# Two normalised attention layers followed by gated and shared expert layers

A Trainium2 kernel in raw Bass, and a series of changes to it. Each change is traced through the code, then its result is given.

Both attention layers run over eight batches, four head groups per batch and sixteen units per group, with the tensor, scalar and vector engines each walking the same unit order in its own program. In most units the tensor engine issues a `score_max` product two groups ahead, a `score` product, and a `weigh` product that lags behind; the vector engine takes the maxima, the scalar engine the exponentials, and in layer 1 the gpsimd engine and the vector engine apply a penalty. `banks[0:5]` are split into the rings `mxb` and `scb`, while `m0` is shared by turns of maxima and contexts, by the next batch's projections and by gate work, placed at units named in the tables `SPARE`, `SCALAR_NEXT` and `VECTOR_NEXT`. Counting semaphores order every hand-over, and `spare_last` holds the count due before the next write of `m0`. The sync engine spills the split q and k parts, stacks them and loads the shift rows, and later phases project the contexts and run the experts.

## The inputs

The reference program's inputs, by name, type and shape:

~~~text
L0_attn_x: float32 [8, 512, 128]
L0_attn_Wqkv: float32 [128, 384]
L0_attn_bqkv: float32 [384]
L0_attn_Wout: float32 [128, 128]
L0_attn_bout: float32 [128]
L0_ffn_gate_w: float32 [8, 128]
L0_ffn_gate_b: float32 [8]
L0_ffn_expert_w: float32 [8, 128, 128]
L0_ffn_expert_b: float32 [8, 128]
L1_attn_Wq: float32 [128, 128]
L1_attn_bq: float32 [128]
L1_attn_Wk: float32 [128, 128]
L1_attn_bk: float32 [128]
L1_attn_Wv: float32 [128, 128]
L1_attn_bv: float32 [128]
L1_attn_Wg: float32 [128, 1]
L1_attn_bg: float32 [1]
L1_ffn_shared_up: float32 [1, 128, 512]
L1_ffn_shared_down: float32 [1, 512, 128]
L1_ffn_routed_up: float32 [8, 128, 512]
L1_ffn_routed_down: float32 [8, 512, 128]
L1_ffn_router_w: float32 [128, 8]
~~~

## The kernel

This version passes the check below. Parts that the changes do not touch are left out, as marked.

~~~python
from contextlib import ExitStack
import numpy as np
import concourse.bass as bass
from concourse import mybir
ALU = mybir.AluOpType
ACT = mybir.ActivationFunctionType
AX = mybir.AxisListType
F32 = mybir.dt.float32
BF16 = mybir.dt.bfloat16
F16 = mybir.dt.float16
P = 128
B, S, D = 8, 512, 128
NH, HD = 16, 8
NT = B * S // P
KB = S // P
NG, HG = 4, 4
UN = KB * HG
E = 8
F = 512
FC = F // P
EPS = 1e-5
KROWS = 72
SHIFT_ROW = 96
PRING = 16
LAG = (3, 6)
TOKENS = B * S
W_SCALE, H_SCALE = 64.0, 16.0
LOADS = 15 + 4
ON_DVE = (2, 6, 10, 14)
N_POOL = UN - len(ON_DVE)
SHIFT = ((2, 3), (3, 4))
NORM = (11, 10)
SPARE = (
    {"every": {1: "maxima", 9: "contexts"},
     "next": {(0, 4): "q", (0, 6): "k", (0, 13): "v"}},
    {"every": {1: "maxima", 9: "contexts"},
     "next": {(0, 7): "q", (0, 13): "k", (0, 15): "v", (1, 7): "gate", (1, 13): "gates",
              (2, 7): "penalty0", (2, 13): "penalty1", (3, 7): "penalty2", (3, 13): "penalty3"}},
)
SCALAR_NEXT = (
    {(0, 1): "xb", (0, 5): "q", (0, 6): "q_hi", (0, 7): "k", (0, 8): "k_hi", (0, 9): "q_mid", (0, 10): "k_mid"},
    {(0, 5): "xb", (0, 8): "q", (0, 9): "q_hi", (0, 13): "q_mid", (0, 14): "k", (0, 15): "k_hi", (1, 2): "k_mid",
     (1, 8): "gate", (1, 12): "reach", (1, 14): "gates",
     (1, 15): "u0", (2, 0): "t0", (2, 1): "s0", (2, 8): "raw0", (2, 5): "u1", (2, 6): "t1", (2, 7): "s1", (2, 14): "raw1",
     (2, 11): "u2", (2, 12): "t2", (2, 13): "s2", (3, 8): "raw2", (3, 2): "u3", (3, 3): "t3", (3, 5): "s3",
     (3, 14): "raw3"},
)
VECTOR_NEXT = (
    {(0, 7): "q_res", (0, 9): "k_res", (0, 10): "q_lo", (0, 12): "k_lo", (0, 15): "v"},
    {(0, 12): "q_res", (0, 14): "q_lo", (1, 0): "v", (1, 1): "k_res", (1, 4): "k_lo", (1, 9): "gate",
     (2, 2): "sum0", (2, 3): "product0", (2, 8): "sum1", (2, 9): "product1",
     (2, 14): "sum2", (2, 15): "product2", (3, 8): "sum3", (3, 9): "product3", (3, 15): "put0"},
)
SPARE_LAST = ({(0, 14): "counts", (1, 12): "weights0", (1, 14): "weights1"}, {})
SCALAR_LAST = ({(1, 13): "weights0", (1, 15): "weights1"}, {(2, 3): "exponentials"})
VECTOR_LAST = (
    {(0, 1): "best", (0, 6): "second", (0, 10): "mask", (1, 0): "shares"},
    {(2, 1): "shifted", (2, 5): "softmax", (2, 9): "best", (2, 13): "second", (3, 1): "gates"},
)
class Chain:
    def __init__(self, eng, sem):
        self.eng, self.sem, self.base, self.k = eng, sem, 0, 0
    def link(self, ins):
        self.k += 1
        ins.then_inc(self.sem, 1)
        self.eng.wait_ge(self.sem, self.base + self.k)
    def start(self, base):
        self.base, self.k = base, 0
    def fill(self, per):
        assert self.k <= per, self.k
        if self.k < per:
            self.eng.sem_inc(self.sem, per - self.k)
def program(nc, io, out):
    ctx = ExitStack()
    with ctx:
        def sb(name, shape, dt=F32):
            return ctx.enter_context(nc.sbuf_tensor(name, shape, dt))
        def sem(name):
            return ctx.enter_context(nc.semaphore(name))
        x = sb("x", [P, NT, D])
        xnT = sb("xnT", [P, TOKENS])
        big = sb("big", [P, 16 * S])
        context = big[:, 0:NT * D].rearrange("p (t d) -> p t d", t=NT)
        penalty = big[:, 0:KB * S].rearrange("p (k q) -> p k q", k=KB)
        penalty_raw = big[:, KB * S:2 * KB * S].rearrange("p (k q) -> p k q", k=KB)
        qst = sb("qst", [P, NG, HG * S], BF16)
        kst = sb("kst", [P, NG, HG * S], BF16)
        probs = sb("probs", [P, PRING, S])
        parts = sb("parts", [P, 6, S], BF16)
        qk_f = sb("qk_f", [P, 2, S])
        qk_r = sb("qk_r", [P, 2, S])
        vexp = sb("vexp", [P, NG, KB, HG, 32])
        vtok = sb("vtok", [P, KB, NH, HD])
        xb = sb("xb", [P, S])
        av_s = sb("av_s", [P, S])
        mx = sb("mx", [P, NG, UN])
        mrow = sb("mrow", [UN, NG, 2, P], BF16)
        wproj = sb("wproj", [P, 2, 3, D])
        wraw = big[:, 6144:6144 + 2 * 3 * D].rearrange("p (l t n) -> p l t n", l=2, t=3)
        wout = sb("wout", [P, D])
        bqk = sb("bqk", [P, 2, 2])
        bv = sb("bv", [P, 2, D])
        bo = sb("bo", [P, 1])
        ident = sb("ident", [P, P])
        ident16 = sb("ident16", [P, P], F16)
        mask_q = sb("mask_q", [P, P], F16)
        mask_k = sb("mask_k", [P, P], F16)
        ones = sb("ones", [P, P])
        dist = sb("dist", [P, 2 * S - P])
        disti = big[:, 7168:7168 + 2 * S - P].bitcast(mybir.dt.int32)
        w_raw = sb("w_raw", [P, 2, 2, F])
        stats = sb("stats", [P, NT, 6])
        lnw = sb("lnw", [P, 5, NT])
        pw = sb("pw", [P, 4, S])
        xn = probs[:, 0:NT * D // S, :].rearrange("p s (t d) -> p (s t) d", t=KB)
        xts = [pw[:, 2 + i, :].rearrange("p (t d) -> p t d", t=KB) for i in range(2)]
        xsplit = sb("xsplit", [P, 2, TOKENS], F16)
        w_split = big[:, 4096:6144].bitcast(F16).rearrange("p (s i f) -> p s i f", s=2, i=4)
        wgate = sb("wgate", [P, 2, E])
        bgate = sb("bgate", [P, E])
        eidx = sb("eidx", [P, E])
        eidx_i = sb("eidx_i", [P, E], mybir.dt.int32)
        gt = sb("gt", [P, 4, NT, E])
        gs = sb("gs", [P, 4, NT])
        cnt = sb("cnt", [P, E])
        ew = big[:, 4096:5120].rearrange("p (e d) -> p e d", e=E)
        ewT = big[:, 5120:6144].rearrange("p (e d) -> p e d", e=E)
        eb = sb("eb", [P, E])
        nb = sb("nb", [P, E])
        bsum = sb("bsum", [P, 1])
        rec = sb("rec", [P, KB, HG])
        ctx_t = sb("ctx_t", [P, KB, HG, HD])
        wg = sb("wg", [P, 1])
        bg = sb("bg", [P, 1])
        nbg = sb("nbg", [P, 1])
        zc = sb("zc", [P, 7, KB])
        lnbase = sb("lnbase", [P, 1])
        zrow = big[:, 6144:6144 + S]
        banks = [ctx.enter_context(nc.psum_tensor(f"bank{i}", [P, S], F32)) for i in range(8)]
        mxb, scb = (banks[0:2], banks[0:3]), (banks[2:5], banks[3:5])
        avb, m0 = banks[5:7], banks[7]
        scratch = nc.dram_tensor("qk_parts", [6, P, S], BF16, kind="Internal")
        d_x, d_w, d_out = sem("d_x"), sem("d_w"), sem("d_out")
        consts = sem("consts")
        cleared = sem("cleared")
        wready = sem("wready")
        ch = {n: sem(f"chain_{n}") for n in ("vector", "scalar", "gpsimd")}
        var_ok = [sem(f"var_ok{l}") for l in (0, 1)]
        std_ok = [sem(f"std_ok{l}") for l in (0, 1)]
        xn_ok = [sem(f"xn_ok{l}") for l in (0, 1)]
        tr_ok = [sem(f"tr_ok{l}") for l in (0, 1)]
        xts_ok = [sem(f"xts_ok{l}") for l in (0, 1)]
        xnT_ok = [sem(f"xnT_ok{l}") for l in (0, 1)]
        logits_ok = [sem(f"logits_ok{l}") for l in (0, 1)]
        gates_chain = sem("gates_chain")
        logits_out, g_sub, g_exp, mask_ok, cnt_ps, cnt_ok, ewT_ps, ewT_ok = (
            sem(n) for n in ("logits_out", "g_sub", "g_exp", "mask_ok", "cnt_ps", "cnt_ok", "ewT_ps", "ewT_ok"))
        A = []
        for l in (0, 1):
            names = ("stacked0 stacked1 stacked2 stacked3 shift0 shift1 shift2 shift3 spilled xb_ok "
                     "qk_ps q_used k_used hi_ok res_ok mid_ok lo_ok v_ps v_ok vexp_ok "
                     "mx_ps mx_ok mt_ps mhi_ok mrow_ok reach_ok sc_ps exp_ok pen_v pen_p av_ps "
                     "av_s_ok avt_ps norm_ok zc_ps ze_ok zc_ok zr_ps zr_ok penx_ok penq_ok "
                     "pent_ps penraw_ok pen_ok").split()
            A.append({n: sem(f"{n}_{l}") for n in names})
        ctile_ok, ct_ps, ctT_ok, op_ps, acc0_ok, ff_ps, acc_ok, yT_ps, x1_ok = (
            sem(n) for n in ("ctile_ok", "ct_ps", "ctT_ok", "op_ps", "acc0_ok", "ff_ps", "acc_ok", "yT_ps", "x1_ok"))
        w_in = [sem("w_in0"), sem("w_in1")]
        w_hi_ok, w_lo_ok, x_hi_ok, x_lo_ok = (sem(n) for n in ("w_hi_ok", "w_lo_ok", "x_hi_ok", "x_lo_ok"))
        up_ps, hid_ok, h_hi_ok, h_lo_ok, dn_ps, add_ok = (
            sem(n) for n in ("up_ps", "hid_ok", "h_hi_ok", "h_lo_ok", "dn_ps", "add_ok"))
        block = ctx.enter_context(nc.Block())
        def n_slot(u):
            return u % PRING
        def ring_bank(ring, g, u):
            return ring[(UN * g + u) % len(ring)]
        def ring_last(ring, g, u):
            i = UN * g + u
            return len(ring) if i >= len(ring) or len(ring) == 2 else (1, 4, 4)[i]
        def over_batches(eng, body):
            body(0, True, False)
            with eng.Fori(1, B - 1) as b:
                body(b, False, False)
            body(B - 1, False, True)
        def unit_key(u):
            return u // HG, u % HG
        def unit_query(u):
            return u // KB, u % KB
        hidden = [probs[:, i * FC:(i + 1) * FC, :] for i in range(2)]
        h_split = [big[:, i * 2048:(i + 1) * 2048].bitcast(F16).rearrange("p (s c q) -> p s c q", s=2, c=FC)
                   for i in range(2)]
        @block.sync
        def _(sp):
            for c in range(4):
                sp.dma_start(x[:, c * 8:(c + 1) * 8, :],
                             io["x"].rearrange("b s d -> (b s) d").rearrange("(t p) d -> p t d", p=P)[:, c * 8:(c + 1) * 8, :]
                             ).then_inc(d_x, 16)
            def expert_load(e):
                if e >= 2:
                    sp.wait_ge(w_lo_ok, 2 * (e - 1))
                up = io["shared_up"][0] if e == 0 else io["routed_up"][e - 1]
                dn = io["shared_down"][0] if e == 0 else io["routed_down"][e - 1]
                sp.dma_start(w_raw[:, e % 2, 0, :], up).then_inc(w_in[e % 2], 16)
                sp.dma_start(w_raw[:, e % 2, 1, :].rearrange("p (c h) -> p c h", c=FC),
                             dn.rearrange("(c p) h -> p c h", p=P)).then_inc(w_in[e % 2], 16)
            for e in range(2):
                expert_load(e)
            sp.wait_ge(cleared, 3)
            for l in (0, 1):
                a = A[l]
                def spill(b):
                    if not (isinstance(b, int) and b == 0):
                        for g in range(NG):
                            sp.wait_ge(a[f"stacked{g}"], 96 * b)
                    sp.wait_ge(a["lo_ok"], 2 * b + 2)
                    sp.dma_start(scratch.ap().rearrange("s p q -> p s q"), parts[:, :, :]).then_inc(a["spilled"], 16)
                    sp.wait_ge(a["spilled"], 16 * b + 16)
                def stack(g):
                    for so in range(3):
                        rows = slice(24 * so, 24 * so + 24)
                        q_src = bass.AP(tensor=scratch.ap().tensor, offset=so * P * S + g * HG * S,
                                        ap=[[0, 3], [NH * S, HD], [1, HG * S]])
                        k_src = bass.AP(tensor=scratch.ap().tensor, offset=3 * P * S + g * HG * S,
                                        ap=[[P * S, 3], [NH * S, HD], [1, HG * S]])
                        sp.dma_start(qst[rows, g, :], q_src).then_inc(a[f"stacked{g}"], 16)
                        sp.dma_start(kst[rows, g, :], k_src).then_inc(a[f"stacked{g}"], 16)
                def shift(G, g):
                    sp.wait_ge(a["mrow_ok"], G + 1)
                    for r in range(2):
                        sp.dma_start(qst[SHIFT_ROW + r:SHIFT_ROW + r + 1, g, :], mrow[0:UN, g, r, :]
                                     ).then_inc(a[f"shift{g}"], 16)
                spill(0)
                for g in range(NG):
                    stack(g)
                shift(0, 0)
                def body(b, first, last):
                    for g in range(NG):
                        G = 4 * b + g
                        if not (first if g == 0 else last):
                            if g == 1:
                                spill(b + 1)
                            sp.wait_ge(a["sc_ps"], UN * G)
                            stack((g - 1) % NG)
                        if not (last and g == NG - 1):
                            shift(G + 1, (g + 1) % NG)
                over_batches(sp, body)
            for e in range(2, E + 1):
                expert_load(e)
            for b in range(B):
                sp.wait_ge(add_ok, 2 + B * E + b + 1)
                sp.dma_start(out[b].rearrange("(t p) d -> p t d", p=P), x[:, 4 * b:4 * b + 4, :]).then_inc(d_out, 16)
            sp.wait_ge(d_out, 16 * B)
        @block.gpsimd
        def _(pool):
            chain = Chain(pool, ch["gpsimd"])
            link = chain.link
            link(nc.gpsimd.memset(ident[:, :], 0.0))
            nc.gpsimd.affine_select(out=ident[:, :], in_=ident[:, :], compare_op=ALU.not_equal, fill=1.0,
                                    base=0, pattern=[[-1, P]], channel_multiplier=1).then_inc(consts, 1)
            link(nc.gpsimd.memset(ident16[:, :], 0.0))
# ... lines 261 to 287 left out
            def body(b, first, last):
                for g in range(NG):
                    G = 4 * b + g
                    for u in range(UN):
                        if u in in_pool:
                            kb = unit_key(u)[0]
                            n = UN * G + u
                            if g == 0:
                                pool.wait_ge(a["pen_ok"], KB * b + kb + 1)
                            pool.wait_ge(a["exp_ok"], n + 1)
                            t = probs[:, n_slot(u), :]
                            nc.gpsimd.tensor_tensor(t, t, penalty[:, kb, :], ALU.mult).then_inc(a["pen_p"], 1)
            over_batches(pool, body)
        @block.scalar
        def _(act):
# ... lines 303 to 326 left out
            def tiles_out(l, b, half, first):
                act.wait_ge(tr_ok[l], b + 1)
                if not first:
                    act.wait_ge(xnT_ok[l], b - 1)
                    act.wait_ge(logits_ok[l], KB * (b - 1))
                nc.scalar.activation(xts[half], banks[half][:, :].rearrange("p (t d) -> p t d", t=KB),
                                     ACT.Copy).then_inc(xts_ok[l], 1)
            def normalise_first(l):
                act.wait_ge(var_ok[l], 1)
                nc.scalar.activation(lnw[:, 4, :], lnw[:, 3, :], ACT.Sqrt).then_inc(std_ok[l], 1)
                tiles_out(l, 0, 0, True)
            def normalise_rest(l):
                tiles_out(l, 1, 1, True)
                with act.Fori(1, B // 2) as t:
                    for half in range(2):
                        tiles_out(l, 2 * t + half, half, False)
                act.wait_ge(xnT_ok[l], B)
                act.wait_ge(logits_ok[l], NT)
            def attention_scalar(l):
                a = A[l]
                def prepare(b, what):
                    if what == "xb":
                        nc.scalar.activation(xb[:, :], xnT[:, bass.ds(b * S, S)], ACT.Copy).then_inc(a["xb_ok"], 1)
                        return
                    t = 0 if what[0] == "q" else 1
                    if what in ("q", "k"):
                        act.wait_ge(a["qk_ps"], 2 * b + t + 1)
                        nc.scalar.activation(qk_f[:, t, :], m0[:, :], ACT.Identity, bias=bqk[:, l, t:t + 1],
                                             scale=(1.0, HD ** -0.5)[t]).then_inc(a[what + "_used"], 1)
                    elif what in ("q_hi", "k_hi"):
                        act.wait_ge(a[what[0] + "_used"], b + 1)
                        nc.scalar.activation(parts[:, 3 * t, :], qk_f[:, t, :], ACT.Copy).then_inc(a["hi_ok"], 1)
                    elif what in ("q_mid", "k_mid"):
                        act.wait_ge(a["res_ok"], 2 * b + t + 1)
                        nc.scalar.activation(parts[:, 3 * t + 1, :], qk_r[:, t, :], ACT.Copy).then_inc(a["mid_ok"], 1)
# ... lines 362 to 398 left out
                def put_v(g):
                    nc.scalar.activation(vexp[:, g, :, :, 0:HD], vtok[:, :, HG * g:HG * g + HG, :], ACT.Copy
                                         ).then_inc(a["vexp_ok"], 1)
                def shift_hi(G, g):
                    act.wait_ge(a["mt_ps"], G + 1)
                    nc.scalar.activation(mrow[:, g, 0, :], m0[0:UN, 0:P], ACT.Copy, scale=-1.0).then_inc(a["mhi_ok"], 1)
                normalise_first(l)
                act.wait_ge(xnT_ok[l], 1)
                for what in ("xb", "q", "q_hi", "k", "k_hi", "q_mid", "k_mid"):
                    prepare(0, what)
                normalise_rest(l)
# ... lines 410 to 422 left out
                def gates(what):
                    if what == "exponentials":
                        act.wait_ge(g_sub, 1)
                        nc.scalar.activation(gt[:, 1, :, :], gt[:, 1, :, :], ACT.Exp).then_inc(g_exp, 1)
                    else:
                        half = int(what[-1])
                        act.wait_ge(ewT_ps, half + 1)
                        act.wait_ge(cnt_ok, 1)
                        for i in range(4):
                            e = 4 * half + i
                            nc.scalar.activation(ewT[:, e, :], m0[:, i * P:(i + 1) * P], ACT.Copy,
                                                 scale=cnt[:, e:e + 1]).then_inc(ewT_ok, 1)
                def tail(G, g):
                    act.wait_ge(a["av_ps"], UN * G)
                    if not isinstance(G, int) or G >= 2:
                        act.wait_ge(a["avt_ps"], G - 1)
                    nc.scalar.activation(av_s[:, :], avb[g % 2][:, :], ACT.Copy).then_inc(a["av_s_ok"], 1)
                def body(b, first, last):
                    for g in range(NG):
                        G = 4 * b + g
                        for u in range(UN):
# ... lines 444 to 447 left out
                            lo = unit_key(u)[0] * P if l == 0 else 0
                            nc.scalar.activation(probs[:, n_slot(u), lo:S], ring_bank(scb[l], g, u)[:, 0:S - lo], ACT.Exp
                                                 ).then_inc(a["exp_ok"], 1)
                            if u == SHIFT[l][0] and not (last and g == NG - 1):
                                shift_hi(G + 1, (g + 1) % NG)
                            if u == lag + 1 and not (first and g == 0):
# ... lines 454 to 457 left out
                            if last:
                                if (g, u) in SCALAR_LAST[l]:
                                    gates(SCALAR_LAST[l][g, u])
                                continue
                            what = SCALAR_NEXT[l].get((g, u))
                            if what == "xb":
                                act.wait_ge(a["v_ps"], b + 1)
                                if l == 1:
                                    act.wait_ge(a["zc_ps"], b + 1)
                            if what == "q_hi":
                                act.wait_ge(a["spilled"], 16 * (b + 1))
                            if what:
# ... lines 470 to 473 left out
            def out_scalar(b, half):
                act.wait_ge(ct_ps, b + 1)
                nc.scalar.activation(av_s[:, :], m0[:, :], ACT.Copy).then_inc(ctT_ok, 1)
                act.wait_ge(op_ps, b + 1)
                nc.scalar.activation(qk_f[:, half, :], banks[6][:, :], ACT.Identity, bias=bsum[:, :]).then_inc(acc0_ok, 1)
            with act.Fori(0, B // 2) as t:
                for half in range(2):
                    out_scalar(2 * t + half, half)
            def weights_hi(e):
                act.wait_ge(w_in[e % 2], 32 * (e // 2 + 1))
                if e >= 2:
                    act.wait_ge(dn_ps, B * (e - 1))
                for i in range(2):
                    nc.scalar.activation(w_split[:, e % 2, 2 * i, :], w_raw[:, e % 2, i, :], ACT.Copy, scale=W_SCALE
                                         ).then_inc(w_hi_ok, 1)
# ... lines 489 to 491 left out
            def experts_pair(e, t, first):
                for half in range(2):
                    n = B * e + 2 * t + half
                    for c in range(FC):
                        act.wait_ge(up_ps, FC * n + c + 1)
                        if c == 0 and not first:
                            act.wait_ge(dn_ps, n - 1)
                        nc.scalar.activation(hidden[half][:, c, :], banks[c][:, :], ACT.Gelu, scale=1.0 / W_SCALE
                                             ).then_inc(hid_ok, 1)
                        act.wait_ge(hid_ok, FC * n + c + 1)
                        nc.scalar.activation(h_split[half][:, 0, c, :], hidden[half][:, c, :], ACT.Copy,
                                             scale=H_SCALE).then_inc(h_hi_ok, 1)
# ... lines 504 to 510 left out
        def _(dve):
# ... lines 512 to 534 left out
            def activations(l, b, half):
                if l == 1:
                    dst = x[:, bass.ds(KB * b, KB), :]
                    vec.tensor_tensor(dst, dst, xn[:, bass.ds(KB * b, KB), :], ALU.add)
                dve.wait_ge(xts_ok[l], b + 1)
                vec.tensor_copy(xnT[:, bass.ds(b * S, S)], xts[half].rearrange("p t d -> p (t d)")
                                ).then_inc(xnT_ok[l], 1)
            def normalise_rest(l):
                activations(l, 1, 1)
                with dve.Fori(1, B // 2) as t:
                    for half in range(2):
                        activations(l, 2 * t + half, half)
            wide = lambda v: v.unsqueeze(2).broadcast_to((P, NT, E))
            gating = Chain(dve, gates_chain)
            def onehot(src, dst, tmp):
                best, at = gs[:, 2, :], gs[:, 3, :]
                idx = eidx[:, :].unsqueeze(1).broadcast_to((P, NT, E))
                gating.link(vec.reduce_max(best, src, AX.X))
                gating.link(vec.tensor_tensor(tmp, src, wide(best), ALU.is_equal))
                gating.link(vec.tensor_tensor(tmp, tmp, idx, ALU.mult))
                gating.link(vec.tensor_reduce(at, tmp, AX.X, ALU.min))
                gating.link(vec.tensor_tensor(dst, idx, wide(at), ALU.is_equal))
            def gates(l, what):
                g, rest, hot, hot2 = gt[:, l, :, :], gt[:, 1 - l, :, :], gt[:, 2, :, :], gt[:, 3, :, :]
                if what == "logits":
                    dve.wait_ge(logits_ok[l], NT)
                    src = banks[2][:, 0:NT * E].rearrange("p (t e) -> p t e", e=E)
                    if l == 0:
                        gb = bgate[:, :].unsqueeze(1).broadcast_to((P, NT, E))
# ... lines 564 to 595 left out
            def attention_vector(l):
                a = A[l]
                lag = LAG[l]
                def prepare(b, what):
                    t = 0 if what[0] == "q" else 1
                    if what in ("q_res", "k_res"):
                        dve.wait_ge(a["hi_ok"], 2 * b + t + 1)
                        vec.tensor_tensor(qk_r[:, t, :], qk_f[:, t, :], parts[:, 3 * t, :], ALU.subtract
                                          ).then_inc(a["res_ok"], 1)
                    elif what in ("q_lo", "k_lo"):
                        dve.wait_ge(a["mid_ok"], 2 * b + t + 1)
                        vec.tensor_tensor(parts[:, 3 * t + 2, :], qk_r[:, t, :], parts[:, 3 * t + 1, :], ALU.subtract
# ... lines 608 to 634 left out
                    elif what[:-1] == "put":
# ... lines 636 to 641 left out
                        vec.tensor_scalar(penalty[:, kb, :], penalty_raw[:, kb, :], 1e-32, None, ALU.max
                                          ).then_inc(a["pen_ok"], 1)
                def maxima(n, G, g, u):
                    j, qb = unit_query(u)
                    width = (qb + 1) * P if l == 0 else S
                    dve.wait_ge(a["mx_ps"], n + 1)
                    vec.reduce_max(mx[:, g, u:u + 1], ring_bank(mxb[l], g, u)[:, 0:width], AX.X).then_inc(a["mx_ok"], 1)
                def shift_mid(G, g):
                    dve.wait_ge(a["mhi_ok"], G + 1)
                    vec.scalar_tensor_tensor(mrow[:, g, 1, :], m0[0:UN, 0:P], -1.0, mrow[:, g, 0, :],
                                             ALU.mult, ALU.subtract).then_inc(a["mrow_ok"], 1)
                def tail(G, g):
                    dve.wait_ge(a["avt_ps"], G)
                    ps = m0[:, :].rearrange("p (q j c) -> p q j c", q=KB, j=HG)
                    link(vec.reciprocal(rec[:, :, :], ps[:, :, :, HD]))
                    ratio = rec[:, :, :].unsqueeze(3).broadcast_to((P, KB, HG, HD))
                    bt = (G - 1) // NG if isinstance(G, int) else None
                    return ps, ratio
                def tail_to(G, g, bt):
                    ps, ratio = tail(G, g)
                    cols = slice(g * HG * HD, (g + 1) * HG * HD)
                    if l == 0:
                        dst = context[:, bass.ds(bt * KB, KB), cols].rearrange("p q (j d) -> p q j d", j=HG)
                        vec.tensor_tensor(dst, ps[:, :, :, 0:HD], ratio, ALU.mult).then_inc(a["norm_ok"], 1)
                    else:
                        link(vec.tensor_tensor(ctx_t[:, :, :, :], ps[:, :, :, 0:HD], ratio, ALU.mult))
                        dst = x[:, bass.ds(bt * KB, KB), cols]
                        vec.tensor_tensor(dst, dst, ctx_t[:, :, :, :].rearrange("p q j d -> p q (j d)"), ALU.add
                                          ).then_inc(a["norm_ok"], 1)
                dve.wait_ge(xn_ok[l], B)
                activations(l, 0, 0)
                for what in ("q_res", "k_res", "q_lo", "k_lo", "v"):
                    prepare(0, what)
                normalise_rest(l)
# ... lines 676 to 678 left out
                for G in range(2):
                    for u in range(UN):
                        maxima(UN * G + u, G, G, u)
                        if l == 1 and u % 8 == 7:
                            i = (UN * G + u) // 8
# ... lines 684 to 691 left out
                def body(b, first, last):
                    chain.start(start + per * b)
                    for g in range(NG):
                        G = 4 * b + g
                        for u in range(UN):
                            if not (last and g >= 2):
                                if u == 0 and not (first and g < 2):
                                    dve.wait_ge(a["mt_ps"], G - 1)
                                maxima(UN * (G + 2) + u, G + 2, (g + 2) % NG, u)
                            if l == 1:
                                v = u - 1
# ... lines 703 to 707 left out
                            if l == 1 and g == 0 and 0 < u < KB and not first:
                                prepare(b, f"put{u}")
                            if u == SHIFT[l][1] and not (last and g == NG - 1):
                                shift_mid(G + 1, (g + 1) % NG)
                            if u == NORM[l] and not (first and g == 0):
                                tail_to(G, (g - 1) % NG, b if g else b - 1)
                            if last:
# ... lines 715 to 743 left out
            def contexts_out(b, half):
                if not (isinstance(b, int) and b < 2):
                    dve.wait_ge(ct_ps, b - 1)
                vec.tensor_copy(xts[half], context[:, bass.ds(b * KB, KB), :]).then_inc(ctile_ok, 1)
            def stream_add(b):
                dve.wait_ge(yT_ps, b + 1)
                dst = x[:, bass.ds(b * KB, KB), :]
                vec.tensor_tensor(dst, dst, banks[4][:, :].rearrange("p (t d) -> p t d", t=KB), ALU.add
                                  ).then_inc(x1_ok, 1)
            def out_pair(t, first, last):
                for half in range(2):
# ... lines 755 to 759 left out
                    for e in range(E):
                        dve.wait_ge(ff_ps, E * b + e + 1)
                        vec.scalar_tensor_tensor(acc, banks[e % 4][:, :], nb[:, e:e + 1], acc, ALU.max, ALU.add
                                                 ).then_inc(acc_ok, 1)
                        if e == 3 and not (first and half == 0):
# ... lines 765 to 773 left out
            def weights_lo(e):
                for i in range(2):
                    dve.wait_ge(w_hi_ok, 2 * e + i + 1)
                    vec.scalar_tensor_tensor(w_split[:, e % 2, 2 * i + 1, :], w_raw[:, e % 2, i, :], W_SCALE,
                                             w_split[:, e % 2, 2 * i, :], ALU.mult, ALU.subtract).then_inc(w_lo_ok, 1)
# ... lines 779 to 783 left out
            def halves_lo(n, half):
                for c in range(FC):
                    dve.wait_ge(h_hi_ok, FC * n + c + 1)
                    vec.scalar_tensor_tensor(h_split[half][:, 1, c, :], hidden[half][:, c, :], H_SCALE,
                                             h_split[half][:, 0, c, :], ALU.mult, ALU.subtract).then_inc(h_lo_ok, 1)
            def expert_add(e, n, b, half):
                dve.wait_ge(dn_ps, n + 1)
                for i in range(KB):
                    t = KB * b + i
                    src = banks[4 + half][:, i * P:(i + 1) * P]
                    gate = 1.0 / (W_SCALE * H_SCALE) if e == 0 else gt[:, 2, t, e - 1:e]
                    ins = vec.scalar_tensor_tensor(x[:, t, :], src, gate, x[:, t, :], ALU.mult, ALU.add)
                ins.then_inc(add_ok, 1)
# ... lines 797 to 810 left out
        def _(pe):
            mm = nc.tensor.matmul
            transpose = nc.tensor.transpose
            def turn_tiles(l, b):
                pe.wait_ge(xn_ok[l], b + 1)
                if b >= 2:
                    pe.wait_ge(xts_ok[l], b - 1)
                for i in range(KB):
                    last = transpose(banks[b % 2][:, i * P:(i + 1) * P], xn[:, KB * b + i, :], ident[:, :])
                last.then_inc(tr_ok[l], 1)
            def gate_logits(l, b):
                pe.wait_ge(xts_ok[l], b + 1)
                for i in range(KB):
                    t8 = (KB * b + i) * E
                    mm(banks[2][:, t8:t8 + E], xts[b % 2][:, i, :], wgate[:, l, :],
                       start=True, stop=True).then_inc(logits_ok[l], 1)
            def normalise_rest(l):
                turn_tiles(l, 1)
                gate_logits(l, 0)
                for b in range(2, B):
                    turn_tiles(l, b)
                    gate_logits(l, b - 1)
                gate_logits(l, B - 1)
            def attention_tensor(l):
# ... lines 835 to 837 left out
                def spare(what, b):
# ... lines 839 to 842 left out
                    if what in ("q", "k"):
                        t = 0 if what == "q" else 1
                        mm(m0[:, :], wproj[:, l, t, :], xb[:, :], start=True, stop=True).then_inc(a["qk_ps"], 1)
                        spare_last[0] = (a[what + "_used"], b + 1)
                    elif what == "v":
                        for kb in range(KB):
                            last = mm(m0[:, kb * P:(kb + 1) * P], xb[:, kb * P:(kb + 1) * P], wproj[:, l, 2, :],
                                      start=True, stop=True)
                        last.then_inc(a["v_ps"], 1)
                        spare_last[0] = (a["v_ok"], b + 1)
                    elif what == "gate":
                        for kb in range(KB):
                            last = mm(m0[:, kb:kb + 1], xb[:, kb * P:(kb + 1) * P], wg[:, :], start=True, stop=True)
                        last.then_inc(a["zc_ps"], 1)
                        spare_last[0] = (a["ze_ok"], b + 1)
# ... lines 858 to 864 left out
                    elif what.startswith("penalty"):
# ... lines 866 to 870 left out
                        spare_last[0] = (a["penraw_ok"], KB * b + i + 1)
                    elif what == "counts":
                        pe.wait_ge(mask_ok, 1)
                        mm(m0[:, 0:NT * E], ones[:, :], gt[:, 0, :, :].rearrange("p t e -> p (t e)"),
# ... lines 875 to 882 left out
                def turn_maxima(G, g):
                    if spare_last[0] is not None:
                        pe.wait_ge(*spare_last[0])
                    pe.wait_ge(a["mx_ok"], UN * (G + 1))
                    transpose(m0[0:UN, 0:P], mx[:, g, :], ident[:, :]).then_inc(a["mt_ps"], 1)
                    spare_last[0] = (a["mrow_ok"], G + 1)
                def turn_context(G):
                    if spare_last[0] is not None:
                        pe.wait_ge(*spare_last[0])
                    pe.wait_ge(a["av_s_ok"], G)
                    for qb in range(KB):
                        last = transpose(m0[:, qb * P:(qb + 1) * P], av_s[:, qb * P:(qb + 1) * P], ident[:, :])
                    last.then_inc(a["avt_ps"], 1)
                    spare_last[0] = (a["norm_ok"], G)
                def score_max(n, g, u, free):
                    j, qb = unit_query(u)
                    bank = ring_bank(mxb[l], g, u)
                    if free is not None:
                        pe.wait_ge(a["mx_ok"], free)
# ... lines 902 to 910 left out
                def score(n, g, u, free):
                    kb, j = unit_key(u)
                    bank = ring_bank(scb[l], g, u)
                    if free is not None:
                        pe.wait_ge(a["exp_ok"], free)
# ... lines 916 to 943 left out
                for G in range(2):
                    pe.wait_ge(a[f"stacked{G}"], 6 * 16)
                    for u in range(UN):
                        n = UN * G + u
                        score_max(n, G, u, n - ring_last(mxb[l], G, u) + 1 if n >= len(mxb[l]) else None)
                        if l == 1 and n % 8 == 3 and n > 8:
                            spare(f"penalty{n // 8 - 1}", 0)
# ... lines 951 to 953 left out
                def body(b, first, last):
                    if not first:
                        spare_last[0] = (a["norm_ok"], NG * b - 1) if l == 0 else (a["penraw_ok"], KB * (b + 1))
                    for g in range(NG):
                        G = 4 * b + g
                        for u in range(UN):
                            if not (last and g >= 2):
                                g2, n2 = (g + 2) % NG, UN * (G + 2) + u
                                if u == 0:
                                    pe.wait_ge(a[f"stacked{g2}"], 6 * 16 * ((b if g < 2 else b + 1) + 1))
                                score_max(n2, g2, u, n2 - ring_last(mxb[l], g2, u) + 1)
                            if u == 0:
                                pe.wait_ge(a[f"shift{g}"], 32 * (b + 1))
                            n = UN * G + u
                            score(n, g, u, None if first and UN * g + u < len(scb[l]) else n - ring_last(scb[l], g, u) + 1)
                            if u >= lag:
                                if u == lag and not (first and g < 1):
# ... lines 971 to 975 left out
                            elif not (first and g == 0):
                                weigh(n - lag, G - 1, (g - 1) % NG, UN + u - lag)
                            every = SPARE[l]["every"].get(u)
                            if every == "maxima" and not (last and g == NG - 1):
                                turn_maxima(G + 1, (g + 1) % NG)
                            if every == "contexts" and not (first and g == 0):
                                turn_context(G)
                            if (g, u) in SPARE[l]["next"] and not last:
                                spare(SPARE[l]["next"][g, u], b + 1)
                            if (g, u) in SPARE_LAST[l] and last:
                                spare(SPARE_LAST[l][g, u], b)
                def vexp_needed(b, g, first):
                    return NG if first else NG * b + g + 1
# ... lines 989 to 995 left out
            def turn_out(b, half):
                pe.wait_ge(ctile_ok, b + 1)
                if not (isinstance(b, int) and b == 0):
                    pe.wait_ge(ctT_ok, b)
                for i in range(KB):
                    last = transpose(m0[:, i * P:(i + 1) * P], xts[half][:, i, :], ident[:, :])
                last.then_inc(ct_ps, 1)
            def project(b):
                pe.wait_ge(ctT_ok, b + 1)
                if not (isinstance(b, int) and b == 0):
                    pe.wait_ge(acc0_ok, b)
                mm(banks[6][:, :], wout[:, :], av_s[:, :], start=True, stop=True).then_inc(op_ps, 1)
            def turn_back(b, half):
                pe.wait_ge(acc_ok, E * b + E)
                if not (isinstance(b, int) and b == 0):
                    pe.wait_ge(x1_ok, b)
                for i in range(KB):
                    last = transpose(banks[4][:, i * P:(i + 1) * P], qk_f[:, half, i * P:(i + 1) * P], ident[:, :])
                last.then_inc(yT_ps, 1)
            def out_pair(t, first, last):
                for half in range(2):
                    b = 2 * t + half
                    for e in range(E):
                        if not (first and half == 0 and e < 4):
                            pe.wait_ge(acc_ok, E * b + e - 3)
                        mm(banks[e % 4][:, :], ewT[:, e, :], xnT[:, bass.ds(b * S, S)], start=True, stop=True
                           ).then_inc(ff_ps, 1)
                        if e == 3:
# ... lines 1024 to 1039 left out
            HALVES = ((0, 0), (0, 1), (1, 0))
            def up(e, n, tb, first):
                for c in range(FC):
                    if not first:
                        pe.wait_ge(hid_ok, FC * (n - 1) + c + 1)
                    for k, (hw, hx) in enumerate(HALVES):
                        last = mm(banks[c][:, :], w_split[:, e % 2, hw, c * P:(c + 1) * P],
                                  xsplit[:, hx, bass.ds(tb * S, S)], start=(k == 0), stop=(k == 2))
                    last.then_inc(up_ps, 1)
            def down(e, n, half):
                pe.wait_ge(h_lo_ok, FC * n + FC)
                pe.wait_ge(add_ok, n + 1)
                for i in range(KB):
                    for c in range(FC):
                        for k, (hh, hw) in enumerate(HALVES):
                            last = mm(banks[4 + half][:, i * P:(i + 1) * P], h_split[half][:, hh, c, i * P:(i + 1) * P],
                                      w_split[:, e % 2, 2 + hw, c * P:(c + 1) * P],
                                      start=(c == 0 and k == 0), stop=(c == FC - 1 and k == 2))
                last.then_inc(dn_ps, 1)
# ... lines 1059 to 1074 left out
_ARGS = {
# ... lines 1076 to 1081 left out
def kernel(**inputs):
# ... lines 1083 to 1086 left out
    for short, name in _ARGS.items():
        a = np.ascontiguousarray(inputs[name])
        arrays["in_" + short] = a
        io[short] = nc.dram_tensor("in_" + short, a.shape, mybir.dt.from_np(a.dtype), kind="ExternalInput").ap()
    out = nc.dram_tensor("out", (B, S, D), F32, kind="ExternalOutput").ap()
# ... lines 1092 to 1095 left out
~~~

## The check

Each version is built for the chip and then run in the instruction-level simulator with its race detector on. The run must end, and the outputs must be finite and agree with the reference within bounds. A version can fail by a data race (a PSUM bank conflict among them), a semaphore race, a deadlock, NaN or inf, wrong values, a read of memory that it has not written, or a refusal by the build. The simulator fills memory that was never written with NaN and refuses most reads of bytes that still belong to an earlier tile.

## Change 1, to the kernel above

~~~diff
--- before.py
+++ after.py
@@ -28,17 +28,17 @@
 LOADS = 15 + 4
 ON_DVE = (2, 6, 10, 14)
 N_POOL = UN - len(ON_DVE)
-SHIFT = ((2, 3), (3, 4))
-NORM = (11, 10)
+SHIFT = ((4, 5), (3, 4))
+NORM = (8, 10)
 SPARE = (
-    {"every": {1: "maxima", 9: "contexts"},
-     "next": {(0, 4): "q", (0, 6): "k", (0, 13): "v"}},
+    {"every": {2: "maxima", 7: "contexts"},
+     "next": {(0, 10): "q", (0, 12): "k", (0, 14): "v"}},
     {"every": {1: "maxima", 9: "contexts"},
      "next": {(0, 7): "q", (0, 13): "k", (0, 15): "v", (1, 7): "gate", (1, 13): "gates",
               (2, 7): "penalty0", (2, 13): "penalty1", (3, 7): "penalty2", (3, 13): "penalty3"}},
 )
 SCALAR_NEXT = (
-    {(0, 1): "xb", (0, 5): "q", (0, 6): "q_hi", (0, 7): "k", (0, 8): "k_hi", (0, 9): "q_mid", (0, 10): "k_mid"},
+    {(0, 5): "xb", (0, 11): "q", (0, 12): "q_hi", (0, 13): "k", (0, 14): "k_hi", (0, 15): "q_mid", (1, 0): "k_mid"},
     {(0, 5): "xb", (0, 8): "q", (0, 9): "q_hi", (0, 13): "q_mid", (0, 14): "k", (0, 15): "k_hi", (1, 2): "k_mid",
      (1, 8): "gate", (1, 12): "reach", (1, 14): "gates",
      (1, 15): "u0", (2, 0): "t0", (2, 1): "s0", (2, 8): "raw0", (2, 5): "u1", (2, 6): "t1", (2, 7): "s1", (2, 14): "raw1",
@@ -46,7 +46,7 @@
      (3, 14): "raw3"},
 )
 VECTOR_NEXT = (
-    {(0, 7): "q_res", (0, 9): "k_res", (0, 10): "q_lo", (0, 12): "k_lo", (0, 15): "v"},
+    {(0, 13): "q_res", (0, 15): "k_res", (1, 0): "v", (1, 1): "q_lo", (1, 2): "k_lo"},
     {(0, 12): "q_res", (0, 14): "q_lo", (1, 0): "v", (1, 1): "k_res", (1, 4): "k_lo", (1, 9): "gate",
      (2, 2): "sum0", (2, 3): "product0", (2, 8): "sum1", (2, 9): "product1",
      (2, 14): "sum2", (2, 15): "product2", (3, 8): "sum3", (3, 9): "product3", (3, 15): "put0"},
~~~

In layer 0 this moves the turns of the maxima and contexts, the shift, the normalisation and the next batch's q, k and v work to other units on the tensor, scalar and vector engines. Two things are to be checked: whether every wait before a write of `m0` is met by a reader that needs no later product, and whether `hi_ok`, `res_ok`, `mid_ok` and `lo_ok` still count q before k.

`turn_maxima` writes `m0` at unit 2; `shift_hi` reads it at scalar unit 4 and `shift_mid` at vector unit 5. `turn_context` at unit 7 waits for that `mrow_ok`, with the score and `score_max` products through unit 7 already issued. `tail_to` reads at unit 8, before the q product at unit 10, the last batch's products at units 12 and 14, and the next group's `turn_maxima`. The scalar engine reads q at unit 11 and k at unit 13; the k and v products are due those counts at units 12 and 14, behind the scores of those units. v is read at (1, 0), and the next `turn_maxima` comes at (1, 2). `xb` is copied at (0, 5), five units before q. Each reader needs only products issued before the write that waits for it, so every wait is met.

`hi_ok` rises for q at (0, 12) and for k at (0, 14), `res_ok` at (0, 13) and (0, 15), `mid_ok` at (0, 15) and (1, 0), `lo_ok` at (1, 1) and (1, 2). The waits on `2 * b + t + 1` take t = 0 for q and 1 for k, and each step stands at a later unit than the step it waits for. All four still count q before k.

Verdict: it passes the check.

Result: the version passed the check.

## Change 2, to the kernel above

~~~diff
--- before.py
+++ after.py
@@ -51,8 +51,8 @@
      (2, 2): "sum0", (2, 3): "product0", (2, 8): "sum1", (2, 9): "product1",
      (2, 14): "sum2", (2, 15): "product2", (3, 8): "sum3", (3, 9): "product3", (3, 15): "put0"},
 )
-SPARE_LAST = ({(0, 14): "counts", (1, 12): "weights0", (1, 14): "weights1"}, {})
-SCALAR_LAST = ({(1, 13): "weights0", (1, 15): "weights1"}, {(2, 3): "exponentials"})
+SPARE_LAST = ({(0, 14): "counts", (1, 10): "weights0", (1, 12): "weights1"}, {})
+SCALAR_LAST = ({(1, 11): "weights0", (1, 13): "weights1"}, {(2, 3): "exponentials"})
 VECTOR_LAST = (
     {(0, 1): "best", (0, 6): "second", (0, 10): "mask", (1, 0): "shares"},
     {(2, 1): "shifted", (2, 5): "softmax", (2, 9): "best", (2, 13): "second", (3, 1): "gates"},
~~~

In the last batch of layer 0 this issues `weights0` and `weights1`, and the scalar copies that read them, two units earlier. Two things are to be checked: whether each copy into `ewT` has read `m0` before the next product overwrites it, and whether the `norm_ok` count due before `weights0` writes `m0` can be reached with only the `score_max` products issued by then.

Each half's four copies stand behind `act.wait_ge(ewT_ps, half + 1)` and each adds one to `ewT_ok`, so half 0 has been read at a count of 4 and half 1 at 8. The copies sit at (1, 11) and (1, 13), one unit after their products. This place is never tested, because `weights0` does not get as far as writing.

In batch 7, group 1 has G = 29. `turn_context(29)` at unit 9 fills `m0` and leaves `spare_last[0] = (a["norm_ok"], G)`, so 29 is due before `weights0` at unit 10. `norm_ok` stands at 28, and the next increment is `tail_to` at vector unit 11, since `NORM[0]` is 11. In that unit `maxima` comes first, with n = 16 * 31 + 11 = 507, and waits for `mx_ps` of 508.

Through unit 10 the tensor engine has issued `score_max` 0 to 506, which is 507 products. Number 507 belongs to unit 11, behind `weights0`, and the Trainium skill's "TensorE: Matmul & The Clock Gate" states that matmuls start in program order. The tensor engine waits for `tail_to`, `tail_to` for `maxima`, and `maxima` for that product: a deadlock.

Verdict: it deadlocks.

Result: the version deadlocked.

~~~text
DeadlockException: Deadlock detected!
simulate(): machine quiescent with 54 timeline(s) still parked — deadlock:
  core 0 I-10104: parked on DeviceAcquire { device: Engine { engine: PE, component: WAIT_STAGE }, role: OTHER, parts: DeviceParts { mask: 65535, mode: 0 } }
  core 0 I-10104: parked on SemWait { wait: SyncWait { sync_type: semaphore, id: 165, ant_name: Some("norm_ok_0"), wait_mode: sem_ge_imm, wait_value: Some(29), wait_reg: None }, receive_overhead_ns: 29 }
  core 0 I-10105: parked on DeviceAcquire { device: Engine { engine: PE, component: WAIT_STAGE }, role: OTHER, parts: DeviceParts { mask: 65535, mode: 0 } }
  core 0 I-10106: parked on DeviceAcquire { device: Engine { engine: PE, component: WAIT_STAGE }, role: OTHER, parts: DeviceParts { mask: 65535, mode: 0 } }
[cut]
~~~

## Change 3, on top of change 1

~~~diff
--- before.py
+++ after.py
@@ -51,8 +51,8 @@
      (2, 2): "sum0", (2, 3): "product0", (2, 8): "sum1", (2, 9): "product1",
      (2, 14): "sum2", (2, 15): "product2", (3, 8): "sum3", (3, 9): "product3", (3, 15): "put0"},
 )
-SPARE_LAST = ({(0, 14): "counts", (1, 12): "weights0", (1, 14): "weights1"}, {})
-SCALAR_LAST = ({(1, 13): "weights0", (1, 15): "weights1"}, {(2, 3): "exponentials"})
+SPARE_LAST = ({(0, 14): "counts", (1, 10): "weights0", (1, 12): "weights1"}, {})
+SCALAR_LAST = ({(1, 11): "weights0", (1, 13): "weights1"}, {(2, 3): "exponentials"})
 VECTOR_LAST = (
     {(0, 1): "best", (0, 6): "second", (0, 10): "mask", (1, 0): "shares"},
     {(2, 1): "shifted", (2, 5): "softmax", (2, 9): "best", (2, 13): "second", (3, 1): "gates"},
~~~

In the last batch of layer 0 this issues `weights0` and `weights1`, and the scalar copies that read them, two units earlier. Two things are to be checked: whether the `norm_ok` count due before `weights0` writes `m0` can be reached with only the `score_max` products issued by then, and whether `ewT_ps` and `ewT_ok` keep each half's copies between its product and the next write of `m0`.

In batch 7, group 1 has G = 29. `turn_context(29)` at unit 7 writes `m0` and records `norm_ok` of 29. `NORM[0]` is 8, so `tail_to` runs at vector unit 8, after `maxima` with n = 16 * 31 + 8 = 504. At unit 10 the tensor engine has issued `score_max` through 506, and that one waited for `mx_ok` of 505, which includes maxima 504. Only `tail_to` remains before `weights0`, and its `avt_ps` comes from unit 7. The count of 29 needs no further product.

The writers of `m0` follow in the order `turn_maxima` at 2, `turn_context` at 7, `weights0` at 10, `weights1` at 12, then `turn_maxima` at (2, 2). Neither product has moved past another writer or its reader. Half 0's copies wait for `ewT_ps` of 1 and raise `ewT_ok` to 4 at scalar unit 11, after an exponential whose score is issued at unit 11, ahead of `weights1`. Half 1's wait for `ewT_ps` of 2 and raise `ewT_ok` to 8 at unit 13, whose score precedes (2, 2). Both counts are reachable where they are due, so each half's copies stay between its product and the next write.

Verdict: it passes the check.

Result: the version passed the check.

## Change 4, to the kernel above

~~~diff
--- before.py
+++ after.py
@@ -51,8 +51,8 @@
      (2, 2): "sum0", (2, 3): "product0", (2, 8): "sum1", (2, 9): "product1",
      (2, 14): "sum2", (2, 15): "product2", (3, 8): "sum3", (3, 9): "product3", (3, 15): "put0"},
 )
-SPARE_LAST = ({(0, 14): "counts", (1, 12): "weights0", (1, 14): "weights1"}, {})
-SCALAR_LAST = ({(1, 13): "weights0", (1, 15): "weights1"}, {(2, 3): "exponentials"})
+SPARE_LAST = ({(0, 14): "counts", (1, 10): "weights0", (1, 12): "weights1"}, {})
+SCALAR_LAST = ({(1, 11): "weights0", (1, 13): "weights1"}, {(2, 3): "exponentials"})
 VECTOR_LAST = (
     {(0, 1): "best", (0, 6): "second", (0, 10): "mask", (1, 0): "shares"},
     {(2, 1): "shifted", (2, 5): "softmax", (2, 9): "best", (2, 13): "second", (3, 1): "gates"},
@@ -137,7 +137,7 @@
         lnbase = sb("lnbase", [P, 1])
         zrow = big[:, 6144:6144 + S]
         banks = [ctx.enter_context(nc.psum_tensor(f"bank{i}", [P, S], F32)) for i in range(8)]
-        mxb, scb = (banks[0:2], banks[0:3]), (banks[2:5], banks[3:5])
+        mxb, scb = (banks[0:3], banks[0:3]), (banks[3:5], banks[3:5])
         avb, m0 = banks[5:7], banks[7]
         scratch = nc.dram_tensor("qk_parts", [6, P, S], BF16, kind="Internal")
         d_x, d_w, d_out = sem("d_x"), sem("d_w"), sem("d_out")
~~~

This issues the last batch's `weights0` and `weights1` and their copies two units earlier in layer 0, and moves `banks[2]` from that layer's `scb` ring to its `mxb` ring. Two things are to be checked: whether the gate logits in `banks[2]` are read before `score_max` first writes there, and whether `norm_ok` can reach the count due before `weights0` with the `score_max` products already issued.

`gate_logits` writes `banks[2]`, and `gates` under `"logits"` reads it after `dve.wait_ge(logits_ok[l], NT)`. In layer 0 the first `score_max` on that bank is now n = 2, with `free` None. That hand-over lies at the start of the layer and has no part in any `norm_ok` count; what stops this version lies in batch 7.

There group 1 has G = 29. `turn_context(29)` at unit 9 records `spare_last[0] = (a["norm_ok"], G)`, so 29 is due before `weights0` writes `m0` at unit 10. The count is 28. The vector engine adds the next one in `tail_to` at unit 11, `NORM[0]`, after `maxima` with n = 16 * 31 + 11 = 507, which waits for `mx_ps` of 508.

The third bank loosens the wait of `score_max` 506 to `mx_ok` of 504, but moves no product to another unit. Numbers 0 to 506 have been issued, 507 in all; number 507 belongs to unit 11, behind `weights0`. The tensor engine waits for `norm_ok`, `tail_to` waits behind `maxima` 507, and `maxima` 507 waits for the product behind `weights0`. No engine can move, a deadlock.

Verdict: it deadlocks.

Result: the version deadlocked.

~~~text
DeadlockException: Deadlock detected!
simulate(): machine quiescent with 54 timeline(s) still parked — deadlock:
  core 0 I-10108: parked on DeviceAcquire { device: Engine { engine: PE, component: WAIT_STAGE }, role: OTHER, parts: DeviceParts { mask: 65535, mode: 0 } }
  core 0 I-10108: parked on SemWait { wait: SyncWait { sync_type: semaphore, id: 165, ant_name: Some("norm_ok_0"), wait_mode: sem_ge_imm, wait_value: Some(29), wait_reg: None }, receive_overhead_ns: 29 }
  core 0 I-10109: parked on DeviceAcquire { device: Engine { engine: PE, component: WAIT_STAGE }, role: OTHER, parts: DeviceParts { mask: 65535, mode: 0 } }
  core 0 I-10110: parked on DeviceAcquire { device: Engine { engine: PE, component: WAIT_STAGE }, role: OTHER, parts: DeviceParts { mask: 65535, mode: 0 } }
[cut]
~~~
